# A change to a kernel

A Trainium2 kernel in raw Bass. Each change is traced through the code before it is run; then its result is given, and at the end why.

## The inputs

From the reference program:

~~~python
kernel_name = 'mk_gnn_resnorm_d1_gnn_r32_0fb87e'
~~~

The reference program's inputs, by name, type and shape:

~~~text
x: float32 [3125, 64]
src: int32 [103125]
dst: int32 [103125]
L0_gnn_l0_Wl: float32 [64, 256]
L0_gnn_l0_bl: float32 [256]
L0_gnn_l0_Wr: float32 [64, 256]
L0_gnn_l0_br: float32 [256]
L0_gnn_l0_att: float32 [4, 64]
L0_gnn_l0_bias: float32 [256]
L0_gnn_l1_Wl: float32 [256, 256]
L0_gnn_l1_bl: float32 [256]
L0_gnn_l1_Wr: float32 [256, 256]
L0_gnn_l1_br: float32 [256]
L0_gnn_l1_att: float32 [4, 64]
L0_gnn_l1_bias: float32 [256]
L0_gnn_l2_Wl: float32 [256, 256]
L0_gnn_l2_bl: float32 [256]
L0_gnn_l2_Wr: float32 [256, 256]
L0_gnn_l2_br: float32 [256]
L0_gnn_l2_att: float32 [4, 64]
L0_gnn_l2_bias: float32 [256]
L0_gnn_l3_Wl: float32 [256, 64]
L0_gnn_l3_bl: float32 [64]
L0_gnn_l3_Wr: float32 [256, 64]
L0_gnn_l3_br: float32 [64]
L0_gnn_l3_att: float32 [1, 64]
L0_gnn_l3_bias: float32 [64]
L0_gnn_ln_w: float32 [64]
L0_gnn_ln_b: float32 [64]
~~~

## The kernel

This version passes the check below. Parts that the changes do not touch are left out, as marked.

~~~python
from contextlib import ExitStack
import concourse.bass as bass
from concourse import mybir
F32 = mybir.dt.float32
BF16 = mybir.dt.bfloat16
I32 = mybir.dt.int32
ALU = mybir.AluOpType
ACT = mybir.ActivationFunctionType
AX = mybir.AxisListType
P = 128
CT = 32
GT = 4
NG = CT // GT
HMAX = 4
LAG = NG + 5
BIG = 2.0 ** 100
SLOPE_ATT = 0.2
SLOPE_OUT = 0.01
EPS = 1e-5
PARTS = 3
SV = 18
SP_ = 4
SA = 4
def ceil_div(a, b):
    return -(-a // b)
def lin(c, a, b):
    i, k = c
    return a * k + b if i is None else i * (2 * a) + (a * k + b)
def shift(c, d):
    return (c[0], c[1] + d)
def program(nc, x, src, dst, layers, ln_w, ln_b, out):
    N, F = x.shape
    E = src.shape[0]
    NB = ceil_div(N, P)
    OT = ceil_div(E, P)
    NC = ceil_div(OT + NB - 1, CT)
    NC += NC % 2
    NT = NC * CT
    TG = ceil_div(NT, P)
    NL = len(layers)
    HS = [lay["att"].shape[0] for lay in layers]
    FS = [h * F for h in HS]
    FP = [max(f, P) for f in FS]
    WR = [FP[l] + HS[l] for l in range(NL)]
    WS = [FS[l] + 2 * HS[l] for l in range(NL)]
    KI = [F] + FS[:-1]
    KC = [ceil_div(k, P) for k in KI]
    KP = [min(k, P) for k in KI]
    WROW, WSUM, FMAX = max(WR), max(WS), max(FS)
    AREA = NB * WROW
    EDIV = max(d for d in range(1, P + 1) if E % d == 0)
    EROW = E // EDIV
    LASTN = N - (NB - 1) * P
    NPAD = (OT + 1) * P - E
    W_DMAS = [0]
    for l in range(NL):
        W_DMAS.append(W_DMAS[-1] + 16 * (2 * KC[l] + 4 + HS[l]))
    W_DMAS = W_DMAS[1:]
    with ExitStack() as ctx:
        def sb(name, shape, dt=F32):
            return ctx.enter_context(nc.sbuf_tensor(name, shape, dt))
        def sem(name):
            return ctx.enter_context(nc.semaphore(name))
        def dram(name, shape, dt=F32):
            return nc.dram_tensor(name, shape, dt, kind="Internal").ap()
        dst_d = dram("dst_padded", (OT + 1, P), I32)
        src_d = dram("src_padded", (OT + 1, P), I32)
        loc_d = dram("loc_rows", (TG * P, P), BF16)
        key_d = dram("key_rows", ((TG * P + 2) * P,))
        blk_d = dram("block_of_tile", (TG * P,), I32)
        table = [dram(f"table{l}", (NB * P, WR[l])) for l in range(NL)]
        ring = sb("ring", [P, 2 * CT * WROW])
        acc = sb("acc", [P, NB, WSUM])
        xr_parts = sb("xr_parts", [P, PARTS, NB, FMAX], BF16)
        s_self = sb("s_self", [P, NB, HMAX])
        ident = sb("ident", [P, P])
        iota_row = sb("iota_row", [P, P])
        iota_col = sb("iota_col", [P, 1])
        tile_no = sb("tile_no", [P, TG])
        block_edge = sb("block_edge", [P, NB - 1])
        ones = sb("ones", [P, P])
        pads = sb("pads", [1, 2, NPAD], I32)
        fpad = sb("fpad", [1, P])
        loc_e = sb("loc_e", [P, TG * P])
        src_e = sb("src_e", [P, TG * P], I32)
        block_row = sb("block_row", [1, NT], I32)
        pen_f = sb("pen_f", [P, NC, P], BF16)
        pen_b = sb("pen_b", [P, NC, P], BF16)
        chunk_cont = sb("chunk_cont", [1, NC])
        row_pen_f = sb("row_pen_f", [1, NC, CT], BF16)
        row_pen_b = sb("row_pen_b", [1, NC, CT], BF16)
        heads_pen_f = sb("heads_pen_f", [1, HMAX, CT + 1])
# ... lines 93 to 97 left out
        oht = sb("oht", [P, 2, 2 * GT * P], BF16)
        oh = sb("oh", [P, 2, GT, P])
        relu_z = sb("relu_z", [P, 2, GT, 2, P])
        weighted = sb("weighted", [P, 2, GT, WSUM])
# ... lines 102 to 126 left out
        ps_z = ctx.enter_context(nc.psum_tensor("ps_z", [P, 2, 2, 512], F32))
        ps_s = ctx.enter_context(nc.psum_tensor("ps_s", [P, 2, 256], F32))
        ps_m = ctx.enter_context(nc.psum_tensor("ps_m", [P, 512], F32))
        ps_o = ctx.enter_context(nc.psum_tensor("ps_o", [P, 2, 512], F32))
# ... lines 131 to 135 left out
        PM_T, PM_L, PM_F, PM_C, PM_B = 0, P, 2 * P, 3 * P, 3 * P + 2
        PM_PROB, PM_MAX = PM_L, PM_F
# ... lines 138 to 149 left out
        stored = sem("stored")
        keys_in = sem("keys_in")
# ... lines 152 to 174 left out
        gathered = [sem(f"gathered{j}") for j in range(2 * NG)]
# ... lines 176 to 178 left out
        oht_ready = sem("oht_ready")
        z_ready = sem("z_ready")
        relu_ready = sem("relu_ready")
        scored = sem("scored")
        sm_v = sem("sm_v")
# ... lines 184 to 186 left out
        prepared = sem("prepared")
        columns = sem("columns")
        summed = sem("summed")
        flushed = sem("flushed")
        rescaled = sem("rescaled")
        block = ctx.enter_context(nc.Block())
        def area(which, width):
            o = which * AREA
            return ring[:, o:o + NB * width].rearrange("p (b f) -> p b f", b=NB)
        def turned_in(l):
            return ring[:, AREA:AREA + KC[l] * NB * P].rearrange("p (k n) -> p k n", k=KC[l])
        x_place = acc[:, :, 0:F]
        def prep(o, n, dt=F32):
            v = ring[:, o:o + n]
            return v if dt == F32 else v.bitcast(dt)
        TP = TG * P
        dst_l, dst_f, junk = prep(0, EROW, I32), prep(EROW, EROW), prep(2 * EROW, EROW)
        PR = 3 * EROW
        dst_r, src_r = prep(PR, TP, I32), prep(PR + TP, TP, I32)
        loc_w, valid, key_w, src_w = (prep(PR + k * TP, TP) for k in (2, 3, 4, 5))
        loc_bf = ring[:, PR + 6 * TP:PR + 6 * TP + TP // 2].bitcast(BF16)
# ... lines 208 to 221 left out
        joined, cont = ring[0:1, o:o + NT], ring[0:1, o + NT:o + 2 * NT + 1]
        def rows(l, x2, t, n):
            s = (x2 * CT + t) * WR[l]
            return ring[:, s:s + n * WR[l]].rearrange("p (t w) -> p t w", t=n)
        def slots(c, old, new):
            def due(g):
                if g < LAG - NG:
                    return (shift(c, -2), g + 2 * NG - LAG) if old else None
                return (shift(c, -1), g + NG - LAG) if new else None
            return [(g, due(g), due(g + 1)) for g in range(NG)]
        def edge_phase(eng, l, run):
            b = l * NC
            for c, scores, softmax, old, new in ((b, True, False, False, False), (b + 1, True, True, False, True)):
                run((None, c), scores, softmax, slots((None, c), old, new))
            with eng.Fori(0, NC // 2 - 1) as i:
                for k in (2, 3):
                    run((i, b + k), True, True, slots((i, b + k), True, True))
            for c, scores, softmax, old, new in ((b + NC, False, True, True, True), (b + NC + 1, False, False, True, False)):
                run((None, c), scores, softmax, slots((None, c), old, new))
        def block_of(eng, l, c, t):
            return eng.value_load(block_row[0:1, bass.ds(local(l, c, CT, t), 1)], min_val=0, max_val=NB - 1)
        def y_root(q):
            return tiny[:, 6:7] if q == 0 else small[:, 4, 0:NB]
        def par(c):
            return c[1] % 2
        def local(l, c, a, b):
            return lin(shift(c, -l * NC), a, b)
        def at_least(eng, s, value):
            if not isinstance(value, int) or value > 0:
                eng.wait_ge(s, value)
        def broadcast(v):
            return v.rearrange("(o f) -> o f", o=1).partition_broadcast(P)[:, 0, :]
        @block.sync
        def _(sp):
# ... lines 256 to 259 left out
            for a, v, k in ((dst_d, dst, 0), (src_d, src, 1)):
# ... lines 261 to 266 left out
                sp.dma_start(flat[E:E + NPAD].rearrange("(r e) -> r e", r=1), pads[0:1, k, :]).then_inc(padded, 16)
            for a in (0, (TG * P + 1) * P):
                sp.dma_start(key_d[a:a + P].rearrange("(r e) -> r e", r=1), fpad[0:1, :]).then_inc(stored, 16)
            with nc.allow_non_contiguous_dma(reason="one word per tile, once"):
                sp.wait_ge(keys_ready, 1)
                sp.dma_start(key_d[P:(TG * P + 1) * P].rearrange("(g p e) -> p g e", p=P, e=P),
                             key_w.rearrange("p (g e) -> p g e", g=TG)).then_inc(stored, 16)
                sp.dma_start(loc_d.rearrange("(g p) e -> p g e", p=P),
                             loc_bf.rearrange("p (g e) -> p g e", g=TG)).then_inc(stored, 16)
                sp.dma_start(blk_d.rearrange("(g p) -> p g", p=P), blk_i).then_inc(stored, 16)
                sp.wait_ge(stored, 5 * 16)
                sp.wait_ge(prep_taken, 1)
                sp.dma_start(block_row[:, :], blk_d[0:NT].rearrange("(o t) -> o t", o=1)).then_inc(keys_in, 16)
                for j, s in enumerate((0, -1, 1)):
                    view = key_d[P + s:P + s + NT * P].rearrange("(c t e) -> t c e", t=CT, e=P)
                    for h in range(HMAX):
                        sp.dma_start(key_t[j][h * CT:(h + 1) * CT, :, :], view).then_inc(keys_in, 16)
                sp.dma_start(first_key, key_d[P:(NT + 2) * P].rearrange("(o t e) -> o t e", o=1, e=P)[:, :, 0]).then_inc(keys_in, 16)
                sp.dma_start(last_key, key_d[0:(NT + 1) * P].rearrange("(o t e) -> o t e", o=1, e=P)[:, :, P - 1]).then_inc(keys_in, 16)
            sp.wait_ge(x_room, 1)
            sp.dma_start(x_place[:, 0:NB - 1, :], x[0:(NB - 1) * P, :].rearrange("(b p) f -> p b f", p=P)).then_inc(x_in, 16)
            sp.dma_start(x_place[0:LASTN, NB - 1, :], x[(NB - 1) * P:N, :]).then_inc(x_in, 16)
            def load_weights(l):
                lay = layers[l]
                sp.wait_ge(att_room, l + 1)
                for q, name in enumerate(("Wl", "Wr")):
                    for k in range(KC[l]):
                        sp.dma_start(weights[0:KP[l], k, q * FS[l]:(q + 1) * FS[l]],
                                     lay[name][k * P:k * P + KP[l], :]).then_inc(weights_in, 16)
                for q, name in enumerate(("bl", "br")):
                    sp.dma_start(bias_in[:, q * FS[l]:(q + 1) * FS[l]], broadcast(lay[name])).then_inc(weights_in, 16)
                sp.dma_start(bias_out[:, 0:FS[l]], broadcast(lay["bias"])).then_inc(weights_in, 16)
                sp.dma_start(att_hi[:, 0:FS[l]], broadcast(lay["att"].rearrange("h f -> (h f)"))).then_inc(weights_in, 16)
                with nc.allow_non_contiguous_dma(reason="a column of attention weights"):
                    for h in range(HS[l]):
                        a = h * F % P
                        sp.dma_start(att_bd[a:a + F, h * F // P, h:h + 1],
                                     lay["att"][h, :].rearrange("(f o) -> f o", o=1)).then_inc(weights_in, 16)
            def local_destinations(l, c, j):
                at_least(sp, oht_ready, lin(c, NG // 2, j - 1))
                sp.dma_start(locbc[:, j % 2, :],
                             loc_d[bass.ds(local(l, c, CT, j * 2 * GT), 2 * GT), :]
                             .rearrange("t e -> (t e)").rearrange("(o f) -> o f", o=1).partition_broadcast(P)[:, 0, :]
                             ).then_inc(loc_in[j % 2], 16)
            for l in range(NL):
                load_weights(l)
                sp.wait_ge(table_ready, l + 1)
                sp.dma_start(table[l].rearrange("(b p) f -> p b f", p=P), area(0, WR[l])).then_inc(table_out, 16)
                for c in range(2):
                    for j in range(NG // 2):
                        local_destinations(l, (None, l * NC + c), j)
                with sp.Fori(0, NC // 2 - 1) as i:
                    for k in (2, 3):
                        for j in range(NG // 2):
                            local_destinations(l, (i, l * NC + k), j)
                sp.wait_ge(prepared, (l + 1) * NC * NG)
                sp.dma_start(area(1, WR[l]), table[l].rearrange("(b p) f -> p b f", p=P)).then_inc(table_again, 16)
            sp.wait_ge(x_again_room, 1)
            sp.dma_start(x_place[:, 0:NB - 1, :], x[0:(NB - 1) * P, :].rearrange("(b p) f -> p b f", p=P)).then_inc(x_in, 16)
            sp.dma_start(x_place[0:LASTN, NB - 1, :], x[(NB - 1) * P:N, :]).then_inc(x_in, 16)
# ... lines 327 to 334 left out
        def _(pool):
            n = [0]
            def link(ins):
                n[0] += 1
                ins.then_inc(pool_own, 1)
                pool.wait_ge(pool_own, n[0])
            pool.memset(pads[:, 1, :], 0)
# ... lines 342 to 357 left out
            for g in range(TG):
                for a, r in ((dst_d, dst_r), (src_d, src_r)):
                    pool.indirect_dma_start(r[:, g * P:(g + 1) * P], None, a[:, :],
                                            bass.IndirectOffsetOnAxis(ap=run_i[:, g:g + 1], axis=0)).then_inc(rows_in, 16)
            def gather(l, c, first):
                x2 = par(c)
                if not first:
                    pool.wait_ge(scored, lin(c, NG, -NG))
                pool.tensor_copy(idx[:, x2, :], src_e[:, bass.ds(local(l, c, CT, 0), CT)]).then_inc(idx_ready, 1)
                pool.wait_ge(idx_ready, lin(c, 1, 1))
                for g in range(NG):
                    at_least(pool, prepared, lin(c, NG, g + 1 - 2 * NG))
                    pool.sem_inc(pool_go, 1)
                    for k in range(GT):
                        t = g * GT + k
                        pool.indirect_dma_start(rows(l, x2, t, 1)[:, 0, :], None, table[l][:, :],
                                                bass.IndirectOffsetOnAxis(ap=idx[:, x2, t:t + 1], axis=0)
                                                ).then_inc(gathered[x2 * NG + g], 16)
            for l in range(NL):
                if l == 0:
# ... lines 378 to 385 left out
        def _(act):
            def relu(l, c, g):
                v = lin(c, NG, g)
                act.wait_ge(z_ready, lin(c, NG, g + 1))
                at_least(act, scored, lin(c, NG, g - 1))
                nk = FP[l] // P
                act.activation(relu_z[:, g % 2, :, 0:nk, :],
                               ps_z[:, g % 2, :, :].rearrange("p a b -> p (a b)")[:, 0:GT * nk * P]
                               .rearrange("p (t k e) -> p t k e", t=GT, k=nk), ACT.Relu).then_inc(relu_ready, 1)
            def softmax(l, c):
                act.wait_ge(sm_v, lin(c, SV, 17))
                act.activation(prob_t[:, :], shifted[:, :], ACT.Exp).then_inc(sm_a, 1)
                act.activation(rescale[:, :], carry_col[:, 2:], ACT.Exp).then_inc(sm_a, 1)
                act.wait_ge(sm_p, lin(c, SP_, 4))
                for d, o in ((prob_e, PM_PROB), (max_e, PM_MAX)):
                    act.activation(d[:, par(c), :, :], ps_m[:, o:o + P].rearrange("p (h t) -> p t h", h=HMAX),
                                   ACT.Copy).then_inc(sm_a, 1)
            def row_penalties(l, c):
                at_least(act, sm_v, lin(c, SV, 7 - SV))
                for d, v in ((heads_pen_f[:, :, 1:CT + 1], row_pen_f), (heads_pen_b[:, :, :], row_pen_b)):
                    ins = act.activation(d, v[:, bass.ds(local(l, c, 1, 0), 1), :].broadcast_to([1, HMAX, CT]), ACT.Copy)
                ins.then_inc(row_pen, 1)
            def weight_columns(l, c, g):
                h = HS[l]
                w = weighted[:, g % 2, :, :]
                act.wait_ge(sm_a, lin(c, SA, 4))
                at_least(act, summed, lin(c, CT, GT * (g - 1)))
                t = slice(g * GT, (g + 1) * GT)
                act.activation(w[:, :, 0:h * (F + 1)].rearrange("p t (h f) -> p t h f", h=h)[:, :, :, F],
                               prob_e[:, par(c), t, 0:h], ACT.Copy)
                act.activation(w[:, :, h * (F + 1):h * (F + 2)], max_e[:, par(c), t, 0:h],
                               ACT.Copy).then_inc(columns, 1)
            def run_chunk(l):
                def run(c, scores, soft, plan):
                    for g, _, ahead in plan:
                        if scores:
                            relu(l, c, g)
                        if soft and g == 0:
                            row_penalties(l, shift(c, -1))
                        if soft and g == 3:
                            softmax(l, shift(c, -1))
                        if ahead:
                            weight_columns(l, *ahead)
                return run
            act.wait_ge(lists_ready, 1)
            for l in range(NL):
                for b in range(NB):
                    act.wait_ge(turned, l * NB + b + 1)
                    act.activation(turned_in(l)[0:KP[l], :, b * P:(b + 1) * P],
                                   ps_z[0:KP[l], b % 4 // 2, b % 2, 0:KC[l] * P].rearrange("p (k n) -> p k n", k=KC[l]),
# ... lines 436 to 438 left out
                for k in (2, 3):
                    ins = act.activation(small[:, k, :], small[:, k, :], ACT.Exp)
                ins.then_inc(merge_exp, 1)
            for q, v in enumerate((tiny[:, 3:4], small[:, 2, 0:NB])):
                act.wait_ge(root_go, q + 1)
                act.activation(y_root(q), v, ACT.Sqrt).then_inc(root_done, 1)
        @block.tensor
        def _(pe):
            pe.wait_ge(const_ready, 2)
            pe.wait_ge(counts_ready, 1)
            pe.matmul(ps_m[:, 0:NB - 1], ones[0:EDIV, :], cnt[0:EDIV, :], start=True, stop=True).then_inc(counts_sum, 1)
            pe.wait_ge(keys_ready, 1)
            for g in range(TG):
                if g >= 2:
                    pe.wait_ge(taken, g - 1)
                for k, w in enumerate((loc_w, src_w)):
                    ins = pe.transpose(ps_o[:, g % 2, k * P:(k + 1) * P], w[:, g * P:(g + 1) * P], ident[:, :])
                ins.then_inc(prep_turned, 1)
            def z_group(l, c, g):
                x2, nk = par(c), FP[l] // P
                blks = [block_of(pe, l, c, g * GT + k) for k in range(GT)]
                if g % 2 == 0:
                    pe.wait_ge(oht_ready, lin(c, NG // 2, g // 2 + 1))
                pe.wait_ge(gathered[x2 * NG + g], lin(c, 32, 64 - 32 * x2))
                z = ps_z[:, g % 2, :, :].rearrange("p a b -> p (a b)")
                for k in range(GT):
                    t = g * GT + k
                    for q in range(nk):
                        zk = z[:, (k * nk + q) * P:(k * nk + q + 1) * P]
                        pe.matmul(zk, rows(l, x2, t, 1)[:, 0, q * P:(q + 1) * P], ident[:, :],
                                  is_transpose=True, start=True, stop=False)
                        for r in range(PARTS):
                            ins = pe.matmul(zk, xr_parts[:, r, bass.ds(blks[k], 1), q * P:(q + 1) * P].rearrange("p b f -> p (b f)"),
                                            oht[:, g // 2 % 2, (g % 2 * GT + k) * P:(g % 2 * GT + k + 1) * P],
                                            start=False, stop=(r == PARTS - 1))
                ins.then_inc(z_ready, 1)
            def score_group(l, c, g):
                h, nk = HS[l], FP[l] // P
                pe.wait_ge(relu_ready, lin(c, NG, g + 1))
                for k in range(GT):
                    s = ps_s[:, par(c), g * GT + k:g * GT + k + (h - 1) * CT + 1:CT]
                    for q in range(nk):
                        ins = pe.matmul(s, relu_z[:, g % 2, k, q, :], att_bd[:, q, 0:h], start=(q == 0), stop=(q == nk - 1))
                ins.then_inc(scored, 1)
            def softmax(l, c, step):
                pe.wait_ge(sm_v, lin(c, SV, (1, 3, 12, 18)[step]))
                if step == 0:
                    at_least(pe, sm_a, lin(c, SA, 0))
                    ins = pe.transpose(ps_m[:, PM_T:PM_T + P], score[:, :], ident[:, :])
                elif step == 1:
                    pe.transpose(ps_m[0:1, PM_L:PM_L + P], run_fwd[:, P - 1:P], ident[:, :])
                    ins = pe.transpose(ps_m[0:1, PM_F:PM_F + P], run_bwd[:, 0:1], ident[:, :])
                elif step == 2:
                    for q, v in enumerate((carry_f, carry_b)):
                        pe.matmul(ps_m[:, PM_C + q:PM_C + q + 1], v[:, :, :].rearrange("o h t -> o (h t)"),
                                  ones[0:1, 0:1], start=True, stop=True)
                    ins = pe.matmul(ps_m[:, PM_B:PM_B + HMAX], first_hot[:, :], boundary[:, 1, :], start=True, stop=True)
                else:
                    pe.wait_ge(sm_a, lin(c, SA, 1))
                    pe.transpose(ps_m[:, PM_PROB:PM_PROB + P], prob_t[:, :], ident[:, :])
                    ins = pe.transpose(ps_m[:, PM_MAX:PM_MAX + P], max_last[:, :], ident[:, :])
                ins.then_inc(sm_p, 1)
            def sum_group(l, c, g):
                pe.wait_ge(prepared, lin(c, NG, g + 1))
                pe.wait_ge(columns, lin(c, NG, g + 1))
                for k in range(GT):
                    at_least(pe, flushed, lin(c, CT, g * GT + k - 1))
                    pe.matmul(ps_o[:, k % 2, 0:WS[l]], oh[:, g % 2, k, :], weighted[:, g % 2, k, 0:WS[l]],
                              start=True, stop=True).then_inc(summed, 1)
            def run_chunk(l):
                def run(c, scores, soft, plan):
                    for g, sums, _ in plan:
                        if g == 0 and soft:
                            score_group(l, shift(c, -1), NG - 1)
                        if g > 0 and scores:
                            score_group(l, c, g - 1)
                        if scores:
                            z_group(l, c, g)
                        if soft and g < SP_:
                            softmax(l, shift(c, -1), g)
                        if sums:
                            sum_group(l, *sums)
                return run
            def total(q):
                pe.wait_ge(stat_ready, q + 1)
                pe.matmul(ps_m[:, q:q + 1], ones[:, :], tiny[:, q:q + 1], start=True, stop=True).then_inc(stat_sum, 1)
            for l in range(NL):
                pe.wait_ge(h_ready, l + 1)
# ... lines 527 to 529 left out
                for b in range(NB):
                    at_least(pe, turned_out, l * NB + b - 3 if b >= 4 else 0)
                    for k in range(KC[l]):
                        ins = pe.transpose(ps_z[0:KP[l], b % 4 // 2, b % 2, k * P:(k + 1) * P],
                                           h[:, b, k * P:k * P + KP[l]], ident[:, :])
                    ins.then_inc(turned, 1)
                pe.wait_ge(weights_in, W_DMAS[l])
                pe.wait_ge(turned_out, (l + 1) * NB)
                for b in range(NB):
                    at_least(pe, taken, TG + l * NB + b - 1 if b >= 2 else TG)
                    for k in range(KC[l]):
                        ins = pe.matmul(ps_o[:, b % 2, 0:2 * FS[l]], turned_in(l)[0:KP[l], k, b * P:(b + 1) * P],
                                        weights[0:KP[l], k, 0:2 * FS[l]], start=(k == 0), stop=(k == KC[l] - 1))
                    ins.then_inc(projected, 1)
                pe.wait_ge(att_ready, l + 1)
                edge_phase(pe, l, run_chunk(l))
# ... lines 546 to 548 left out
        def _(dve):
            n = [0]
            def link(ins):
                n[0] += 1
                ins.then_inc(dve_own, 1)
                dve.wait_ge(dve_own, n[0])
            dve.memset(acc[:, :, :], 0.0)
            dve.memset(run_row[:, :, :], -BIG)
            dve.memset(score[:, :], 0.0)
            dve.memset(heads_pen_f[:, :, :], -BIG)
            dve.memset(row_pen_b[:, :, :], -BIG)
            dve.memset(carry_pen_b[:, :, :], -BIG)
            dve.memset(czero, 0.0)
            link(dve.memset(carry_b[:, :, :], -BIG))
            dve.sem_inc(x_room, 1)
            dve.sem_inc(h_ready, 1)
            dve.wait_ge(dst_in, 16)
            link(dve.tensor_copy(dst_f[0:EDIV, :], dst_l[0:EDIV, :]))
            for b in range(1, NB):
                link(dve.tensor_scalar(junk[0:EDIV, :], dst_f[0:EDIV, :], float(b * P), None, ALU.is_lt))
# ... lines 569 to 582 left out
            def wide(v):
                return v.unsqueeze(1).broadcast_to([P, TG, NB - 1])
# ... lines 585 to 592 left out
            link(dve.tensor_scalar(blk128, blk_f, float(P), None, ALU.mult))
            dve.wait_ge(rows_in, 16 * 2 * TG)
            dst3, loc3 = (v.rearrange("p (g e) -> p g e", g=TG) for v in (dst_r, loc_w))
            link(dve.tensor_tensor(loc3, dst3, blk128.unsqueeze(2).broadcast_to([P, TG, P]), ALU.subtract))
# ... lines 597 to 612 left out
            dve.sem_inc(prep_taken, 1)
            dve.wait_ge(keys_in, 16 * (1 + 3 * HMAX + 2))
            link(dve.tensor_tensor(key_t[1], key_t[0], key_t[1], ALU.not_equal))
            link(dve.tensor_scalar(pen_f[:, :, :], key_t[1], -BIG, None, ALU.mult))
# ... lines 617 to 620 left out
            def penalty(o, v):
                link(dve.tensor_scalar(o, v, -1.0, BIG, ALU.add, ALU.mult))
# ... lines 623 to 648 left out
                def heads(v):
                    return v.rearrange("p (h f) -> p h f", h=hh)
# ... lines 651 to 668 left out
            def one_hot_t(l, c, j):
                dve.wait_ge(loc_in[j % 2], lin(c, 32, 16 * (j // 2 + 1)))
                at_least(dve, z_ready, lin(c, NG, 2 * j - 2))
                dve.tensor_scalar(oht[:, j % 2, :], locbc[:, j % 2, :], iota_col[:, 0:1], None,
                                  ALU.is_equal).then_inc(oht_ready, 1)
            def softmax(l, c, step):
                def done(k):
                    dve.wait_ge(sm_v, lin(c, SV, k))
                hh = HS[l]
                cl = local(l, c, 1, 0)
                def of_chunk(v):
                    return v[:, bass.ds(cl, 1)]
                def flat(v):
                    return v.rearrange("p c e -> p (c e)")
                turned_score = ps_m[:, PM_T:PM_T + P]
                if step == 0:
                    dve.wait_ge(scored, lin(c, NG, NG))
                    dve.tensor_tensor(score[:, 0:hh * CT].rearrange("p (h t) -> p h t", h=hh),
                                      ps_s[:, par(c), 0:hh * CT].rearrange("p (h t) -> p h t", h=hh),
                                      rows(l, par(c), 0, CT)[:, :, FP[l]:FP[l] + hh].rearrange("p t h -> p h t"),
                                      ALU.add).then_inc(sm_v, 1)
                elif step == 1:
                    dve.wait_ge(sm_p, lin(c, SP_, 1))
                    dve.tensor_tensor_scan(run_fwd[:, :], flat(of_chunk(pen_f)), turned_score, -BIG,
                                           ALU.add, ALU.max).then_inc(sm_v, 1)
                    dve.tensor_tensor_scan(run_bwd[:, ::-1], flat(of_chunk(pen_b)), turned_score[:, ::-1],
                                           -BIG, ALU.add, ALU.max).then_inc(sm_v, 1)
                elif step == 2:
                    dve.wait_ge(sm_p, lin(c, SP_, 2))
                    dve.tensor_copy(run_in[:, :, 1:CT + 1], ps_m[0:1, PM_L:PM_L + P].rearrange("o (h t) -> o h t", h=HMAX)
                                    ).then_inc(sm_v, 1)
# ... lines 700 to 711 left out
                    dve.tensor_tensor(carry_f[:, :, :], run_row[:, :, 0:CT],
                                      of_chunk(carry_pen_f).broadcast_to([1, HMAX, CT]), ALU.add).then_inc(sm_v, 1)
                    done(7)
                    dve.tensor_tensor(carry_b[:, :, 0:CT - 1], back_row[:, :, 1:CT],
# ... lines 716 to 720 left out
                    dve.tensor_scalar(boundary[:, 1, :], boundary[:, 0, :], 0.0, chunk_cont[:, bass.ds(cl, 1)],
                                      ALU.min, ALU.mult).then_inc(sm_v, 1)
                    dve.tensor_scalar(first_hot[:, :], iota_row[0:1, :], loc_e[0:1, bass.ds(local(l, c, CT, 0), 1)], None,
                                      ALU.is_equal).then_inc(sm_v, 1)
                else:
                    dve.wait_ge(sm_p, lin(c, SP_, 3))
                    dve.tensor_copy(carry_col[:, :], ps_m[:, PM_C:PM_B + HMAX]).then_inc(sm_v, 1)
                    done(13)
# ... lines 729 to 732 left out
                    done(15)
                    dve.tensor_tensor(edge_max[:, :], run_fwd[:, :], run_bwd[:, :], ALU.max).then_inc(sm_v, 1)
                    done(16)
                    dve.tensor_tensor(shifted[:, :], turned_score, edge_max[:, :], ALU.subtract).then_inc(sm_v, 1)
                    dve.scalar_tensor_tensor(out=max_last[:, ::-1], in0=flat(of_chunk(pen_b)), scalar=-1.0 / BIG,
                                             in1=edge_max[:, ::-1], op0=ALU.mult, op1=ALU.mult).then_inc(sm_v, 1)
            def prepare(l, c, g):
                hh = HS[l]
                dve.wait_ge(sm_a, lin(c, SA, 3))
                for k in range(GT):
                    dve.tensor_scalar(oh[:, g % 2, k, :], iota_row[:, :],
                                      loc_e[:, bass.ds(local(l, c, CT, g * GT + k), 1)], None, ALU.is_equal)
                dve.tensor_tensor(weighted[:, g % 2, :, 0:hh * (F + 1)].rearrange("p t (h f) -> p t h f", h=hh)[:, :, :, 0:F],
                                  rows(l, par(c), g * GT, GT)[:, :, 0:FS[l]].rearrange("p t (h f) -> p t h f", h=hh),
                                  prob_e[:, par(c), g * GT:(g + 1) * GT, 0:hh].unsqueeze(3).broadcast_to([P, GT, hh, F]),
                                  ALU.mult).then_inc(prepared, 1)
            def flush(l, c, g):
                hh = HS[l]
                sums_of = [acc[:, bass.ds(block_of(dve, l, c, g * GT + k), 1), :] for k in range(GT)]
                if g == 0:
                    a = sums_of[0][:, :, 0:hh * (F + 1)].rearrange("p b (h f) -> p (b h) f", h=hh)
                    at_least(dve, flushed, lin(c, CT, 0))
                    dve.tensor_tensor(a, a, rescale[:, 0:hh].unsqueeze(2).broadcast_to([P, hh, F + 1]),
                                      ALU.mult).then_inc(rescaled, 1)
                    dve.wait_ge(rescaled, lin(c, 1, 1))
                for k in range(GT):
                    a = sums_of[k][:, :, 0:WS[l]].rearrange("p b f -> p (b f)")
                    dve.wait_ge(summed, lin(c, CT, g * GT + k + 1))
                    at_least(dve, flushed, lin(c, CT, g * GT + k))
                    dve.tensor_tensor(a, a, ps_o[:, k % 2, 0:WS[l]], ALU.add).then_inc(flushed, 1)
            def run_chunk(l):
                def run(c, scores, soft, plan):
                    for g, sums, ahead in plan:
                        if scores and g == 0:
                            one_hot_t(l, c, 0)
                        if soft and g < 4:
                            softmax(l, shift(c, -1), g)
                        if scores and g % 2 == 1 and g < NG - 1:
                            one_hot_t(l, c, g // 2 + 1)
                        if ahead:
                            prepare(l, *ahead)
                        if sums:
                            flush(l, *sums)
                return run
            def merge(l):
                hh, fs = HS[l], FS[l]
                sums = acc[:, :, 0:hh * (F + 1)].rearrange("p b (h f) -> p b h f", h=hh)
                dve.wait_ge(flushed, (l + 1) * NT)
                def v(k):
                    return small[:, k, :].rearrange("p (b h) -> p b h", b=NB)[:, :, 0:hh]
                l_acc, m_acc, self_ = sums[:, :, :, F], acc[:, :, hh * (F + 1):hh * (F + 2)], s_self[:, :, 0:hh]
                if l == 0 or hh < HMAX:
                    dve.memset(small[:, 2, :], 0.0)
                    link(dve.memset(small[:, 3, :], 0.0))
                link(dve.tensor_scalar(v(0), l_acc, 0.5, -BIG, ALU.is_lt, ALU.mult))
                link(dve.tensor_tensor(v(0), v(0), m_acc, ALU.add))
                link(dve.tensor_tensor(v(1), v(0), self_, ALU.max))
                dve.tensor_tensor(v(2), v(0), v(1), ALU.subtract)
                link(dve.tensor_tensor(v(3), self_, v(1), ALU.subtract))
                dve.sem_inc(merge_ready, 1)
                dve.wait_ge(merge_exp, l + 1)
                link(dve.tensor_tensor(v(4), l_acc, v(2), ALU.mult))
                link(dve.tensor_tensor(v(4), v(4), v(3), ALU.add))
                link(dve.reciprocal(v(5), v(4)))
                dve.tensor_tensor(v(6), v(2), v(5), ALU.mult)
                link(dve.tensor_tensor(v(7), v(3), v(5), ALU.mult))
                x_sums = sums[:, :, :, 0:F]
                dve.tensor_tensor(x_sums, x_sums, v(6).unsqueeze(3).broadcast_to([P, NB, hh, F]), ALU.mult)
                dve.wait_ge(table_again, 16 * (l + 1))
                xs = area(1, WR[l])[:, :, 0:fs].rearrange("p b (h f) -> p b h f", h=hh)
                link(dve.tensor_tensor(xs, xs, v(7).unsqueeze(3).broadcast_to([P, NB, hh, F]), ALU.mult))
                h = area(0, fs)
                link(dve.tensor_tensor(h.rearrange("p b (h f) -> p b h f", h=hh), x_sums, xs, ALU.add))
                link(dve.tensor_tensor(h, h, bias_out[:, 0:fs].unsqueeze(1).broadcast_to([P, NB, fs]), ALU.add))
                link(dve.scalar_tensor_tensor(out=h, in0=h, scalar=SLOPE_OUT, in1=h, op0=ALU.mult, op1=ALU.max))
# ... lines 808 to 819 left out
            def over_nodes(v):
                return v.unsqueeze(1).broadcast_to([P, NB, F])
            def over_features(v):
                return v.unsqueeze(2).broadcast_to([P, NB, F])
            def total(q, v):
                link(dve.tensor_reduce(small[:, 0, 0:NB], v, AX.X, ALU.add))
                link(dve.tensor_tensor(small[:, 0, 0:NB], small[:, 0, 0:NB], node_mask[:, :], ALU.mult))
                link(dve.tensor_reduce(tiny[:, q:q + 1], small[:, 0, 0:NB], AX.X, ALU.add))
                dve.sem_inc(stat_ready, 1)
                dve.wait_ge(stat_sum, q + 1)
                link(dve.tensor_scalar(tiny[:, 2 + q:3 + q], ps_m[:, q:q + 1], 1.0 / (N * F), None, ALU.mult))
            def inverse_root(y, v, t, q):
                dve.sem_inc(root_go, 1)
                dve.wait_ge(root_done, q + 1)
                link(dve.reciprocal(y, y_root(q)))
                link(dve.tensor_tensor(t, y, y, ALU.mult))
                link(dve.tensor_tensor(t, t, v, ALU.mult))
                link(dve.tensor_scalar(t, t, -0.5, 1.5, ALU.mult, ALU.add))
                link(dve.tensor_tensor(y, y, t, ALU.mult))
# ... lines 839 to 859 left out
LAYERS = 4
PART_NAMES = ["Wl", "bl", "Wr", "br", "att", "bias"]
def kernel(**inputs):
# ... lines 863 to 868 left out
    def given(name):
        a = np.ascontiguousarray(inputs[name])
        arrays[f"in_{name}"] = a
        return nc.dram_tensor(f"in_{name}", a.shape, mb.dt.from_np(a.dtype), kind="ExternalInput").ap()
# ... lines 873 to 875 left out
    out = nc.dram_tensor("out", x.shape, mb.dt.float32, kind="ExternalOutput").ap()
# ... lines 877 to 880 left out
~~~

## The check

Each version is built for the chip and then run in the instruction-level simulator with its race detector on. The run must end, and the outputs must be finite and agree with the reference within bounds. A version can fail by a data race, a semaphore race, a deadlock, NaN or inf, wrong values, a read of memory that it has not written, or a refusal by the build. The simulator fills memory that was never written with NaN and refuses most reads of bytes that still belong to an earlier tile. The race detector takes semaphore waits and drains, with what follows from them, as order. Queue order serves between TensorE's matmuls and transposes, except in the row-tile case below; on another engine it does not order a compute instruction's write after an earlier compute instruction's read, whatever the distance. It also counts as data races, when nothing orders them, two engines on one PSUM bank and 32-partition quadrant, reads included; two matmuls from different row tiles of one tiling mode into one bank and quadrant; and two Pool instructions in which different Q7 cores both read or both write the same 16 partitions, the cores being counted from each operand's start partition. A wait on an engine's compute instruction covers its earlier compute instructions. Most reads of SBUF or PSUM bytes last written under another tensor's name are refused, padding included.

## Change 1, to the kernel above

~~~diff
--- before.py
+++ after.py
@@ -12,7 +12,7 @@
 GT = 4
 NG = CT // GT
 HMAX = 4
-LAG = NG + 5
+LAG = NG + 6
 BIG = 2.0 ** 100
 SLOPE_ATT = 0.2
 SLOPE_OUT = 0.01
@@ -65,7 +65,7 @@
             return nc.dram_tensor(name, shape, dt, kind="Internal").ap()
         dst_d = dram("dst_padded", (OT + 1, P), I32)
         src_d = dram("src_padded", (OT + 1, P), I32)
-        loc_d = dram("loc_rows", (TG * P, P), BF16)
+        loc_d = dram("loc_rows", (NT + 2 * GT, P), BF16)
         key_d = dram("key_rows", ((TG * P + 2) * P,))
         blk_d = dram("block_of_tile", (TG * P,), I32)
         table = [dram(f"table{l}", (NB * P, WR[l])) for l in range(NL)]
@@ -83,7 +83,7 @@
         fpad = sb("fpad", [1, P])
         loc_e = sb("loc_e", [P, TG * P])
         src_e = sb("src_e", [P, TG * P], I32)
-        block_row = sb("block_row", [1, NT], I32)
+        block_row = sb("block_row", [1, NT + 1], I32)
         pen_f = sb("pen_f", [P, NC, P], BF16)
         pen_b = sb("pen_b", [P, NC, P], BF16)
         chunk_cont = sb("chunk_cont", [1, NC])
@@ -228,7 +228,7 @@
                 if g < LAG - NG:
                     return (shift(c, -2), g + 2 * NG - LAG) if old else None
                 return (shift(c, -1), g + NG - LAG) if new else None
-            return [(g, due(g), due(g + 1)) for g in range(NG)]
+            return [(g, due(g - 1), due(g), due(g + 1)) for g in range(NG)]
         def edge_phase(eng, l, run):
             b = l * NC
             for c, scores, softmax, old, new in ((b, True, False, False, False), (b + 1, True, True, False, True)):
@@ -238,8 +238,11 @@
                     run((i, b + k), True, True, slots((i, b + k), True, True))
             for c, scores, softmax, old, new in ((b + NC, False, True, True, True), (b + NC + 1, False, False, True, False)):
                 run((None, c), scores, softmax, slots((None, c), old, new))
-        def block_of(eng, l, c, t):
-            return eng.value_load(block_row[0:1, bass.ds(local(l, c, CT, t), 1)], min_val=0, max_val=NB - 1)
+        def blocks_of(eng, l, c, t, n):
+            _, v = nc.values_load_multi_w_load_instructions(
+                block_row[0:1, bass.ds(local(l, c, CT, t + 1), n)], engines={eng.engine}, min_val=0, max_val=NB - 1,
+                skip_runtime_bounds_check_because="a count of block ends not after the tile, of NB - 1 in all")
+            return v
         def y_root(q):
             return tiny[:, 6:7] if q == 0 else small[:, 4, 0:NB]
         def par(c):
@@ -271,12 +274,14 @@
                 sp.wait_ge(keys_ready, 1)
                 sp.dma_start(key_d[P:(TG * P + 1) * P].rearrange("(g p e) -> p g e", p=P, e=P),
                              key_w.rearrange("p (g e) -> p g e", g=TG)).then_inc(stored, 16)
-                sp.dma_start(loc_d.rearrange("(g p) e -> p g e", p=P),
-                             loc_bf.rearrange("p (g e) -> p g e", g=TG)).then_inc(stored, 16)
+                for g in range(TG):
+                    r = min(P, NT - g * P)
+                    sp.dma_start(loc_d[g * P:g * P + r, :], loc_bf[0:r, g * P:(g + 1) * P]).then_inc(stored, 16)
+                sp.dma_start(loc_d[NT:NT + 2 * GT, :], loc_bf[0:2 * GT, 0:P]).then_inc(stored, 16)
                 sp.dma_start(blk_d.rearrange("(g p) -> p g", p=P), blk_i).then_inc(stored, 16)
-                sp.wait_ge(stored, 5 * 16)
+                sp.wait_ge(stored, (5 + TG) * 16)
                 sp.wait_ge(prep_taken, 1)
-                sp.dma_start(block_row[:, :], blk_d[0:NT].rearrange("(o t) -> o t", o=1)).then_inc(keys_in, 16)
+                sp.dma_start(block_row[:, 1:NT + 1], blk_d[0:NT].rearrange("(o t) -> o t", o=1)).then_inc(keys_in, 16)
                 for j, s in enumerate((0, -1, 1)):
                     view = key_d[P + s:P + s + NT * P].rearrange("(c t e) -> t c e", t=CT, e=P)
                     for h in range(HMAX):
@@ -312,12 +317,14 @@
                 load_weights(l)
                 sp.wait_ge(table_ready, l + 1)
                 sp.dma_start(table[l].rearrange("(b p) f -> p b f", p=P), area(0, WR[l])).then_inc(table_out, 16)
+                if l == 0:
+                    local_destinations(0, (None, 0), 0)
                 for c in range(2):
-                    for j in range(NG // 2):
+                    for j in range(1, NG // 2 + 1):
                         local_destinations(l, (None, l * NC + c), j)
                 with sp.Fori(0, NC // 2 - 1) as i:
                     for k in (2, 3):
-                        for j in range(NG // 2):
+                        for j in range(1, NG // 2 + 1):
                             local_destinations(l, (i, l * NC + k), j)
                 sp.wait_ge(prepared, (l + 1) * NC * NG)
                 sp.dma_start(area(1, WR[l]), table[l].rearrange("(b p) f -> p b f", p=P)).then_inc(table_again, 16)
@@ -392,10 +399,11 @@
                 act.activation(relu_z[:, g % 2, :, 0:nk, :],
                                ps_z[:, g % 2, :, :].rearrange("p a b -> p (a b)")[:, 0:GT * nk * P]
                                .rearrange("p (t k e) -> p t k e", t=GT, k=nk), ACT.Relu).then_inc(relu_ready, 1)
-            def softmax(l, c):
+            def exponentials(l, c):
                 act.wait_ge(sm_v, lin(c, SV, 17))
                 act.activation(prob_t[:, :], shifted[:, :], ACT.Exp).then_inc(sm_a, 1)
                 act.activation(rescale[:, :], carry_col[:, 2:], ACT.Exp).then_inc(sm_a, 1)
+            def per_edge(l, c):
                 act.wait_ge(sm_p, lin(c, SP_, 4))
                 for d, o in ((prob_e, PM_PROB), (max_e, PM_MAX)):
                     act.activation(d[:, par(c), :, :], ps_m[:, o:o + P].rearrange("p (h t) -> p t h", h=HMAX),
@@ -417,15 +425,18 @@
                                ACT.Copy).then_inc(columns, 1)
             def run_chunk(l):
                 def run(c, scores, soft, plan):
-                    for g, _, ahead in plan:
-                        if scores:
-                            relu(l, c, g)
+                    for g, _, _, ahead in plan:
+                        if soft and g == 5:
+                            per_edge(l, shift(c, -1))
+                        if scores and g > 0:
+                            relu(l, c, g - 1)
                         if soft and g == 0:
+                            relu(l, shift(c, -1), NG - 1)
                             row_penalties(l, shift(c, -1))
-                        if soft and g == 3:
-                            softmax(l, shift(c, -1))
                         if ahead:
                             weight_columns(l, *ahead)
+                        if soft and g == 4:
+                            exponentials(l, shift(c, -1))
                 return run
             act.wait_ge(lists_ready, 1)
             for l in range(NL):
@@ -454,24 +465,24 @@
                 for k, w in enumerate((loc_w, src_w)):
                     ins = pe.transpose(ps_o[:, g % 2, k * P:(k + 1) * P], w[:, g * P:(g + 1) * P], ident[:, :])
                 ins.then_inc(prep_turned, 1)
-            def z_group(l, c, g):
+            def z_tile(l, c, g, k, blk):
                 x2, nk = par(c), FP[l] // P
-                blks = [block_of(pe, l, c, g * GT + k) for k in range(GT)]
-                if g % 2 == 0:
-                    pe.wait_ge(oht_ready, lin(c, NG // 2, g // 2 + 1))
-                pe.wait_ge(gathered[x2 * NG + g], lin(c, 32, 64 - 32 * x2))
                 z = ps_z[:, g % 2, :, :].rearrange("p a b -> p (a b)")
-                for k in range(GT):
-                    t = g * GT + k
-                    for q in range(nk):
-                        zk = z[:, (k * nk + q) * P:(k * nk + q + 1) * P]
-                        pe.matmul(zk, rows(l, x2, t, 1)[:, 0, q * P:(q + 1) * P], ident[:, :],
-                                  is_transpose=True, start=True, stop=False)
-                        for r in range(PARTS):
-                            ins = pe.matmul(zk, xr_parts[:, r, bass.ds(blks[k], 1), q * P:(q + 1) * P].rearrange("p b f -> p (b f)"),
-                                            oht[:, g // 2 % 2, (g % 2 * GT + k) * P:(g % 2 * GT + k + 1) * P],
-                                            start=False, stop=(r == PARTS - 1))
-                ins.then_inc(z_ready, 1)
+                t = g * GT + k
+                if k == 0:
+                    pe.wait_ge(gathered[x2 * NG + g], lin(c, 32, 64 - 32 * x2))
+                for q in range(nk):
+                    zk = z[:, (k * nk + q) * P:(k * nk + q + 1) * P]
+                    pe.matmul(zk, rows(l, x2, t, 1)[:, 0, q * P:(q + 1) * P], ident[:, :],
+                              is_transpose=True, start=True, stop=False)
+                    if g % 2 == 0 and k == 0 and q == 0:
+                        pe.wait_ge(oht_ready, lin(c, NG // 2, g // 2 + 1))
+                    for r in range(PARTS):
+                        ins = pe.matmul(zk, xr_parts[:, r, bass.ds(blk, 1), q * P:(q + 1) * P].rearrange("p b f -> p (b f)"),
+                                        oht[:, g // 2 % 2, (g % 2 * GT + k) * P:(g % 2 * GT + k + 1) * P],
+                                        start=False, stop=(r == PARTS - 1))
+                if k == GT - 1:
+                    ins.then_inc(z_ready, 1)
             def score_group(l, c, g):
                 h, nk = HS[l], FP[l] // P
                 pe.wait_ge(relu_ready, lin(c, NG, g + 1))
@@ -498,26 +509,29 @@
                     pe.transpose(ps_m[:, PM_PROB:PM_PROB + P], prob_t[:, :], ident[:, :])
                     ins = pe.transpose(ps_m[:, PM_MAX:PM_MAX + P], max_last[:, :], ident[:, :])
                 ins.then_inc(sm_p, 1)
-            def sum_group(l, c, g):
-                pe.wait_ge(prepared, lin(c, NG, g + 1))
-                pe.wait_ge(columns, lin(c, NG, g + 1))
-                for k in range(GT):
-                    at_least(pe, flushed, lin(c, CT, g * GT + k - 1))
-                    pe.matmul(ps_o[:, k % 2, 0:WS[l]], oh[:, g % 2, k, :], weighted[:, g % 2, k, 0:WS[l]],
-                              start=True, stop=True).then_inc(summed, 1)
+            def sum_tile(l, c, g, k):
+                if k == 0:
+                    pe.wait_ge(columns, lin(c, NG, g + 1))
+                    pe.wait_ge(prepared, lin(c, NG, g + 1))
+                at_least(pe, flushed, lin(c, CT, g * GT + k - 1))
+                pe.matmul(ps_o[:, k % 2, 0:WS[l]], oh[:, g % 2, k, :], weighted[:, g % 2, k, 0:WS[l]],
+                          start=True, stop=True).then_inc(summed, 1)
             def run_chunk(l):
                 def run(c, scores, soft, plan):
-                    for g, sums, _ in plan:
+                    for g, _, sums, _ in plan:
+                        if scores:
+                            blks = blocks_of(pe, l, c, g * GT, GT)
+                        for k in range(GT):
+                            if scores:
+                                z_tile(l, c, g, k, blks[k])
+                            if sums:
+                                sum_tile(l, *sums, k)
                         if g == 0 and soft:
                             score_group(l, shift(c, -1), NG - 1)
                         if g > 0 and scores:
                             score_group(l, c, g - 1)
-                        if scores:
-                            z_group(l, c, g)
-                        if soft and g < SP_:
-                            softmax(l, shift(c, -1), g)
-                        if sums:
-                            sum_group(l, *sums)
+                        if soft and 0 < g <= SP_:
+                            softmax(l, shift(c, -1), g - 1)
                 return run
             def total(q):
                 pe.wait_ge(stat_ready, q + 1)
@@ -559,6 +573,7 @@
             dve.memset(row_pen_b[:, :, :], -BIG)
             dve.memset(carry_pen_b[:, :, :], -BIG)
             dve.memset(czero, 0.0)
+            dve.memset(block_row[:, 0:1], 0)
             link(dve.memset(carry_b[:, :, :], -BIG))
             dve.sem_inc(x_room, 1)
             dve.sem_inc(h_ready, 1)
@@ -736,43 +751,56 @@
                     dve.tensor_tensor(shifted[:, :], turned_score, edge_max[:, :], ALU.subtract).then_inc(sm_v, 1)
                     dve.scalar_tensor_tensor(out=max_last[:, ::-1], in0=flat(of_chunk(pen_b)), scalar=-1.0 / BIG,
                                              in1=edge_max[:, ::-1], op0=ALU.mult, op1=ALU.mult).then_inc(sm_v, 1)
-            def prepare(l, c, g):
+            def one_hot(l, c, g):
+                dve.tensor_tensor(oh[:, g % 2, :, :], iota_row[:, :].unsqueeze(1).broadcast_to([P, GT, P]),
+                                  loc_e[:, bass.ds(local(l, c, CT, g * GT), GT)].unsqueeze(2).broadcast_to([P, GT, P]),
+                                  ALU.is_equal)
+            def weigh(l, c, g):
                 hh = HS[l]
                 dve.wait_ge(sm_a, lin(c, SA, 3))
-                for k in range(GT):
-                    dve.tensor_scalar(oh[:, g % 2, k, :], iota_row[:, :],
-                                      loc_e[:, bass.ds(local(l, c, CT, g * GT + k), 1)], None, ALU.is_equal)
                 dve.tensor_tensor(weighted[:, g % 2, :, 0:hh * (F + 1)].rearrange("p t (h f) -> p t h f", h=hh)[:, :, :, 0:F],
                                   rows(l, par(c), g * GT, GT)[:, :, 0:FS[l]].rearrange("p t (h f) -> p t h f", h=hh),
                                   prob_e[:, par(c), g * GT:(g + 1) * GT, 0:hh].unsqueeze(3).broadcast_to([P, GT, hh, F]),
                                   ALU.mult).then_inc(prepared, 1)
-            def flush(l, c, g):
+            def flush(l, c, t, blk):
                 hh = HS[l]
-                sums_of = [acc[:, bass.ds(block_of(dve, l, c, g * GT + k), 1), :] for k in range(GT)]
-                if g == 0:
-                    a = sums_of[0][:, :, 0:hh * (F + 1)].rearrange("p b (h f) -> p (b h) f", h=hh)
+                if t == 0:
+                    a = acc[:, bass.ds(blk, 1), 0:hh * (F + 1)].rearrange("p b (h f) -> p (b h) f", h=hh)
                     at_least(dve, flushed, lin(c, CT, 0))
                     dve.tensor_tensor(a, a, rescale[:, 0:hh].unsqueeze(2).broadcast_to([P, hh, F + 1]),
                                       ALU.mult).then_inc(rescaled, 1)
                     dve.wait_ge(rescaled, lin(c, 1, 1))
-                for k in range(GT):
-                    a = sums_of[k][:, :, 0:WS[l]].rearrange("p b f -> p (b f)")
-                    dve.wait_ge(summed, lin(c, CT, g * GT + k + 1))
-                    at_least(dve, flushed, lin(c, CT, g * GT + k))
-                    dve.tensor_tensor(a, a, ps_o[:, k % 2, 0:WS[l]], ALU.add).then_inc(flushed, 1)
+                a = acc[:, bass.ds(blk, 1), 0:WS[l]].rearrange("p b f -> p (b f)")
+                at_least(dve, flushed, lin(c, CT, t))
+                dve.wait_ge(summed, lin(c, CT, t + 1))
+                dve.tensor_tensor(a, a, ps_o[:, t % 2, 0:WS[l]], ALU.add).then_inc(flushed, 1)
             def run_chunk(l):
                 def run(c, scores, soft, plan):
-                    for g, sums, ahead in plan:
-                        if scores and g == 0:
+                    for g, before, sums, ahead in plan:
+                        if before and sums:
+                            blks = blocks_of(dve, l, sums[0], sums[1] * GT - 1, GT)
+                        elif sums:
+                            blks = (None,) + blocks_of(dve, l, sums[0], sums[1] * GT, GT - 1)
+                        elif before:
+                            blks = blocks_of(dve, l, before[0], before[1] * GT + GT - 1, 1)
+                        if scores and g == 0 and c[0] is None and c[1] == 0:
                             one_hot_t(l, c, 0)
-                        if soft and g < 4:
-                            softmax(l, shift(c, -1), g)
-                        if scores and g % 2 == 1 and g < NG - 1:
+                        if before:
+                            flush(l, before[0], before[1] * GT + GT - 1, blks[0])
+                        if soft and 0 < g <= 4:
+                            softmax(l, shift(c, -1), g - 1)
+                        if sums:
+                            flush(l, sums[0], sums[1] * GT, blks[1])
+                        if scores and g % 2 == 1:
                             one_hot_t(l, c, g // 2 + 1)
                         if ahead:
-                            prepare(l, *ahead)
+                            one_hot(l, *ahead)
                         if sums:
-                            flush(l, *sums)
+                            flush(l, sums[0], sums[1] * GT + 1, blks[2])
+                        if ahead:
+                            weigh(l, *ahead)
+                        if sums:
+                            flush(l, sums[0], sums[1] * GT + 2, blks[3])
                 return run
             def merge(l):
                 hh, fs = HS[l], FS[l]
~~~

### Trace

1. The hunks in order.
- `LAG` goes from 13 to 14 with NG = 8.
- `loc_d` gets NT + 8 rows, and `block_row` gets one leading column.
- `slots` yields (g, due(g-1), due(g), due(g+1)).
- `blocks_of` replaces `block_of` and loads several registers at index t + 1.
- `loc_d` is stored by TG + 1 DMAs, and the `stored` target becomes (5 + TG)·16.
- `local_destinations` runs j = 1..4, plus one early j = 0.
- ACT: `relu` lags one group; `softmax` splits into `exponentials` (g = 4) and `per_edge` (g = 5).
- PE: `z_tile` and `sum_tile` interleave per tile. Score groups come after them, and softmax step g-1 comes after the score group.
- DVE: a memset of `block_row` column 0; `one_hot`/`weigh`; per-tile `flush`; the softmax step moves from g to g-1.

2. Slots. For g < 6, due(g) = (c-2, g+2); otherwise it is (c-1, g-6). due(-1) = (c-2, 1), which equals due(7) of the previous chunk, and due(8) = (c-1, 2) equals due(0) of the next. In chunk b+1 `old` is False, so due(0)..due(5) are None there and the first sum is at g = 6. Chunk b+NC+1 ends with `before` = (c-2, 7) at g = 6. All 32 tiles of each chunk are flushed, and `dve.wait_ge(flushed, (l + 1) * NT)` can be met.

3. `loc_d`. `stored` receives 2 pads + 1 key + TG + 1 + 1 block = 5 + TG increments of 16, equal to the new wait. For c = NC-1 and j = 4, `local(l, c, CT, 32)` = NT, so rows NT..NT+7 are read. They were written from `loc_bf[0:2 * GT, 0:P]`, tiles 0..7, which the next layer's chunk 0 needs. In bounds and written.

4. `block_row`. Tile t sits at t + 1. PE reads up to index NT, inside NT + 1 columns. DVE's `sums[1] * GT - 1` with n = 4 starts at index 4g of the chunk, which is tile 4g-1. Column 0 would be read only for local chunk 0, group 0, where `before` is None and the `elif sums` branch starts at index 1. `(None,) + blocks_of(...)` needs a tuple back from the builder; that return type is not visible, so nothing rests on it.

5. `oht` and `locbc`. `one_hot_t(l, c, 4)` waits `loc_in[0]` ≥ 32c + 48, which is chunk c+1's j = 0 under the old count, and `z_ready` ≥ 8c + 6, so groups 4 and 5 have left slot 0. The `oht_ready` total is 1 + 4 per chunk. PE at g = 0 waits 4c + 1, met by the previous chunk's g = 7. The DMA into slot j % 2 waits 4c + j - 1, so the one-hot two back has read it. These counts agree.

6. `ps_z` and `relu_z`. z(g) writes half g % 2. Iteration g-1 ran score(g-2), which waited for `relu_ready` of g-2, so the half is free. At g = 0, score(c-1, 6) ran at the previous g = 7. At g = 1, score(c-1, 7) ran at g = 0. Ordered.

7. `oh`, `weighted` and `ps_o`. Before `one_hot` of G = due(g+1), DVE flushes the last tile of due(g-1) = G-2 behind `summed`, so PE has read that slot. ACT's columns wait `summed` through G-2. PE tile k waits `flushed` for the tile two back, on the same bank. PE k = 1 needs `before`, DVE's first flush of the iteration; k = 2 needs tile 0, flushed after the softmax step. No cycle results: step s on DVE at iteration s+1 needs PE's step s-1, issued at iteration s, and step 0 needs only score(c-1, 7) from iteration 0.

8. `ps_m`, `prob_e`, `rescale`. PE step 3 at g = 4 waits `sm_a` 1, from `exponentials` at ACT's g = 4. `per_edge` at g = 5 waits `sm_p` 4, and it precedes relu(4), needed by PE only at g = 5. `rescale` of chunk c-1 is overwritten after `sm_v` 17, past DVE's earlier read. These hold.

9. `ps_s`. It is `[P, 2, 256]` of F32: 2 × 256 × 4 = 2048 bytes, one whole bank, so both parities share it. The other PSUM tensors take 8192, 2048 and 4096 bytes, so it fills a bank by itself. PE writes it in `score_group`; DVE reads it in softmax step 0, in all 128 partitions. What keeps PE's score(c, 0) behind DVE's read of chunk c-1?
Formerly, at g = 0, PE ran score(c-1, 7), z(c, 0), then softmax step 0 with `pe.wait_ge(sm_v, lin(c, SV, 1))`. Only then, at g = 1, came score(c, 0), so the read was finished.
Now iteration 1 runs the tiles, then `score_group(l, c, g - 1)` = score(c, 0), and only after it `softmax(l, shift(c, -1), g - 1)` with that wait. The guard sits behind the write.

10. Does another wait replace it? Middle trip, c = b+2, iteration 1: due(1) = (c-2, 3) exists. PE's k = 2 waits `flushed` for tile 12 of that chunk. DVE flushes it in iteration 1 after softmax step 0, so that wait covers the read.
First soft trip, c = b+1, iteration 1: due(1) is None, so no `sum_tile` runs. PE's waits before score(b+1, 0):
- `gathered`: Pool waits `scored` ≥ 8b and a `prepared` value from before this layer's first prepare, neither of which involves step 0.
- no `oht_ready`, since g is odd; at g = 0 the value needed was produced in chunk b.
- `relu_ready` 8(b+1) + 1: ACT's relu(b+1, 0) waits `z_ready` and `scored`. Ahead of it, `row_penalties` waits `sm_v` 18b - 11 (negative at b = 0, last layer's otherwise).
None depends on step 0 of chunk b.

11. In the other direction, DVE step 0 of chunk b waits `scored` ≥ 8b + 8, the increment of score(b, 7), and not 8b + 9. So after score(b, 7), DVE's read of parity b and PE's write of the other parity in the same bank are unordered. The Trainium skill's PSUM page says different addresses of one bank and quadrant still collide, with a TensorE write against a VectorE read among the measured pairs. Disjoint columns give no protection.

12. Remaining places. `one_hot` reads `[P, 4, 128]` broadcasts from two SBUF inputs starting at partition 0, a legal form. Its write is covered by `weigh`'s later `prepared`. `block_row` grows by four bytes.

13. Ranking. The `ps_s` conflict occurs in the second chunk of layer 0 and again in each layer, and no semaphore orders it. It is met before any output is compared. No deadlock or wrong count was found, and the tuple return type is the only residual build doubt. The forecast is a data race on the `ps_s` bank between PE's score(b+1, 0) and DVE's softmax step 0 of chunk b.

Verdict before the run: it fails with a data race (chance of passing: 6 in 100).

### Result

The version failed with a data race.

~~~text
PsumBankConflict: PSUM bank conflict (core 0): PE WRITE(ps_s) and the earlier DVE READ(ps_s) both use PSUM bank 4, partitions 0-31, and nothing orders them: the earlier instruction is DVE instruction #423 and engine PE is only synchronized with DVE instructions through #422.
Prior Instruction I-30703 : DVE TensorTensor wait:S[scored]>=8 out=[dt.float32@score_set:[[128, 128], [1, 128]]] in=[dt.float32@ps_s_set:[[512, 128], [1, 128]], dt.float32@ring_set+256:[[16640, 128], [1, 4], [260, 32]]] op=AluOpType.add  update:S[sm_v]++1
Current Instruction I-6522 :  PE Matmult wait:S[relu_ready]>=9 out=[dt.float32@ps_s_set+256:[[512, 128], [32, 4]]] in=[dt.float32@att_bd_set:[[8, 128], [1, 4]], dt.float32@relu_z_set:[[2048, 128], [1, 128]]] start_tensor_calc=True stop_tensor_calc=False tile_size=(128, 128) tile_position=(0, 0) 
~~~

## Trying a fix

Step 9 found it: PE's Matmult is score(1, 0), waiting S[relu_ready]>=9, and DVE instruction #423 is softmax step 0 of chunk 0, waiting S[scored]>=8. Moving the softmax call behind `score_group(l, c, g - 1)` left the write to bank 4 unguarded. It needs the previous chunk's first `sm_v` increment before it.

~~~diff
--- before.py
+++ after.py
@@ -529,4 +529,6 @@
                         if g == 0 and soft:
                             score_group(l, shift(c, -1), NG - 1)
+                        if g == 1 and scores and soft:
+                            pe.wait_ge(sm_v, lin(shift(c, -1), SV, 1))
                         if g > 0 and scores:
                             score_group(l, c, g - 1)
~~~

The new wait puts DVE's only read of ps_s in a chunk before PE's next write there. It cannot close a cycle: step 0 needs score(c-1, 7), issued at g = 0, and DVE's preceding flush needs only sums issued by then. Later scores follow in PE's queue, and the next `sm_v` increment follows PE's step 0. The recounted slots, tiles and banks agree, so the remaining risk is a second fault in later chunks or around left-out lines. Chance of passing: 87 in 100.

The patched version passed the check.

The run confirms that the added wait closes the race and that nothing hidden behind it fails the check; the patched version was not run on a chip. The patch cures the fault and keeps every part of the change. It gives up only the overlap of score(c, 0) with DVE's step 0, which the shared bank forbids. That step 0 holds DVE's only `ps_s` read is seen in the printed lines alone. They show no other place to mend.

## Why change 1 failed

The rule comes from the check: two engines on one PSUM bank and quadrant count as a race unless ordered, reads included. Before the change PE ran softmax step 0, with its `sm_v` wait, at g = 0, before score(c, 0) at g = 1. A chip would be harmed if the two overlapped: the Trainium skill's PSUM page reports an error and wrong data for a TensorE write against a VectorE read. No chip run is given.

The trace in hindsight. The forecast was right. Steps 9 to 11 hold and decided it: the shared bank, the wait that sits behind the write, and the one chunk of a layer where no `sum_tile` wait stands in. Step 4's open doubt over `(None,) + blocks_of(...)` is settled, since the program was built and reached simulation. Step 10's claim about Pool rests partly on left-out lines, because the calls to `gather` are not printed; the message confirms that nothing ordered the pair. The failing run stopped in layer 0, so it did not show the recurrence in later layers. The patched version ran through them and passed.

To carry over. When a call that also carries a wait is moved past a PSUM write, check what else orders that write against another engine's reads and writes of the same bank and quadrant, parities at other columns included. Check it first in the trips where optional work, and its waits, are absent.
